# A change to a kernel

A Trainium2 kernel in raw Bass. Each change is traced through the code before it is run; then its result is given, and at the end why.

## The inputs

From the reference program:

~~~python
kernel_name = 'mk_adaln_d2_jaxref_r8_4f40ed'
~~~

The reference program's inputs, by name, type and shape:

~~~text
L0_attn_x: float32 [16, 512, 128]
L0_attn_w_attn: float32 [128, 384]
L0_attn_w_proj: float32 [128, 128]
L0_ffn_W_r: float32 [128, 128]
L0_ffn_W_k: float32 [128, 128]
L0_ffn_W_v: float32 [128, 128]
L0_ffn_mu_r: float32 [128]
L0_ffn_mu_k: float32 [128]
L0_c: float32 [16, 128]
L0_wmod: float32 [128, 768]
L1_attn_Wq: float32 [128, 128]
L1_attn_Wk: float32 [128, 128]
L1_attn_Wv: float32 [128, 128]
L1_attn_Wg: float32 [128, 128]
L1_attn_Wo: float32 [128, 128]
L1_attn_gn_w: float32 [128]
L1_attn_gn_b: float32 [128]
L1_ffn_Wqkv: float32 [384, 128]
L1_ffn_bqkv: float32 [384]
L1_ffn_Wo: float32 [128, 128]
L1_ffn_bo: float32 [128]
L1_ffn_g1: float32 [128]
L1_ffn_be1: float32 [128]
L1_ffn_g2: float32 [128]
L1_ffn_be2: float32 [128]
L1_ffn_Wg: float32 [8, 128]
L1_ffn_W1: float32 [8, 128, 512]
L1_ffn_b1: float32 [8, 512]
L1_ffn_W2: float32 [8, 512, 128]
L1_ffn_b2: float32 [8, 128]
L1_c: float32 [16, 128]
L1_wmod: float32 [128, 768]
~~~

## The kernel

This version passes the check below. Parts that the changes do not touch are left out, as marked.

~~~python
from contextlib import ExitStack
import concourse.bass as bass
from concourse import mybir
F32 = mybir.dt.float32
I32 = mybir.dt.int32
U32 = mybir.dt.uint32
ALU = mybir.AluOpType
ACT = mybir.ActivationFunctionType
AX = mybir.AxisListType
B, T, C = 16, 512, 128
P = 128
TPB = T // P
NT = B * TPB
H, D = 16, 8
# ... lines 15 to 18 left out
E, DF = 8, 512
FC = DF // P
SLOTS = 71
CAP = B * T + P
TO, RS, MR, XO, GO = P, P + 1, P + 2, P + 3, 2 * P + 3
# ... lines 24 to 30 left out
def wait(e, sem, value):
    if isinstance(value, int) and value <= 0:
        return
    e.wait_ge(sem, value)
def prologue(nc, A, K):
    with ExitStack() as ctx:
        sb = lambda n, s, d=F32: ctx.enter_context(nc.sbuf_tensor(n, s, d))
        sem = lambda n: ctx.enter_context(nc.semaphore(n))
# ... lines 39 to 41 left out
        raw = sb("raw", [P, 12, P])
# ... lines 43 to 53 left out
        mod_ps, mod_done, gate_done = sem("mod_ps"), sem("mod_done"), sem("gate_done")
# ... lines 55 to 57 left out
        bo_ps, vrep, zset, stats = sem("bo_ps"), sem("vrep"), sem("zset"), sem("stats0")
# ... lines 59 to 70 left out
        with nc.Block() as block:
            @block.sync
            def _(sp):
# ... lines 74 to 85 left out
            def _(act):
# ... lines 87 to 114 left out
            def _(pe):
# ... lines 116 to 154 left out
            def _(pool):
# ... lines 156 to 162 left out
            def _(v):
                count = [0]
                def link(ins):
                    count[0] += 1
                    ins.then_inc(chain, 1)
                    v.wait_ge(chain, count[0])
# ... lines 169 to 174 left out
                def x_stats(n):
                    if n % 16 == 0:
                        v.wait_ge(K.x_in[n // 16], 16)
                    tile_stats(v, K, K.X, n, stats)
# ... lines 179 to 203 left out
def finish_stats_vector(v, K, var_ready, std_ready, rstd_ready, part=0, n=slice(0, NT)):
# ... lines 205 to 219 left out
def finish_stats_scalar(act, K, var_ready, std_ready, rstd_ready, part=0, n=slice(0, NT)):
# ... lines 221 to 223 left out
def tile_stats(v, K, x, n, done):
    v.bn_stats(K.bn[:, ds(n, 1), :].rearrange("p a f -> p (a f)"), x[:, ds(n, 1), :].rearrange("p a f -> p (a f)"))\
     .then_inc(done, 1)
def attention(nc, A, K, layer):
# ... lines 228 to 231 left out
    with ExitStack() as ctx:
        sb = lambda n, s, d=F32: ctx.enter_context(nc.sbuf_tensor(f"a{layer}_{n}", s, d))
        sem = lambda n: ctx.enter_context(nc.semaphore(f"a{layer}_{n}"))
# ... lines 235 to 263 left out
        var_ready, std_ready, rstd_ready = sem("var"), sem("std"), sem("rstd")
        half_done, tab_in = sem("half_done"), sem("tab_in")
        xn_ready, xn_T, hT_ready = sem("xn_ready"), sem("xn_T"), sem("hT_ready")
        qkv_ps, v_ready, e_ready, qk_ready = sem("qkv_ps"), sem("v_ready"), sem("e_ready"), sem("qk_ready")
        ones_set, relu_done = sem("ones_set"), sem("relu_done")
# ... lines 269 to 274 left out
        aff_done, sq_done, var_done, sd_done = sem("aff_done"), sem("sq_done"), sem("var_done"), sem("sd_done")
# ... lines 276 to 288 left out
        def act_normalise(act, b, t):
            wait(act, xn_T, 4 * b - 3 + t)
            act.activation(xn[:, t, :], tile(K.X, 4 * b + t), ACT.Identity, bias=column(K.nmr, 4 * b + t),
                           scale=column(K.rstd, 4 * b + t)).then_inc(xn_ready, 1)
# ... lines 293 to 298 left out
        def act_modulate(act, b):
# ... lines 300 to 303 left out
            act.activation(hT[:, :], pT[:, :], ACT.Identity, bias=column(K.mod[:, sh, :], b),
                           scale=column(K.mod[:, scl, :], b)).then_inc(hT_ready, 1)
# ... lines 306 to 416 left out
        def act_yT(act, b, t):
# ... lines 418 to 422 left out
            else:
                wait(act, yT_ready, m)
                act.activation(yaff[:, :], pI[:, YT:YT + P], ACT.Identity, bias=K.cols[:, GN_B:GN_B + 1],
                               scale=K.cols[:, GN_W:GN_W + 1]).then_inc(aff_done, 1)
# ... lines 427 to 453 left out
        def vec_sum(v, b, t):
# ... lines 455 to 457 left out
            rows = D
            if t > 0:
                v.wait_ge(inter_ready, 3 * b + t)
                rows = D + 1
# ... lines 462 to 530 left out
        def act_batch(act, b, half, last=False, more=True):
# ... lines 532 to 553 left out
        def vec_batch(v, b, last=False):
            for t in range(TPB):
                before, out, done = near(b, t, -1), near(b, t, -3), near(b, t, -4)
# ... lines 557 to 578 left out
        def pool_batch(pool, b, half, last=False):
# ... lines 580 to 588 left out
        with nc.Block() as block:
            @block.tensor
            def _(pe):
# ... lines 592 to 611 left out
            def _(act):
# ... lines 613 to 639 left out
            def _(v):
# ... lines 641 to 669 left out
            def _(pool):
# ... lines 671 to 684 left out
            def _(sp):
# ... lines 686 to 697 left out
                if layer == 1:
                    by_batch = A["xs"].rearrange("(t p b) f -> b p t f", p=P, t=TPB)
                    by_group = A["xs"].rearrange("(g n p) f -> g p n f", p=P, n=4)
                    with sp.Fori(0, B - 1) as b:
                        sp.wait_ge(x_done, 4 * b + 4)
                        sp.dma_start(by_batch[ds(b, 1), :, :, :].rearrange("o p t f -> (o p) t f"),
                                     K.X[:, ds(4 * b, 4), :]).then_inc(x_out, 16)
                    for t in range(TPB):
                        sp.wait_ge(x_done, 4 * (B - 1) + t + 1)
                        sp.dma_start(by_batch[B - 1, :, t, :], K.X[:, 4 * (B - 1) + t, :]).then_inc(x_out, 16)
                        if t == 0:
                            sp.wait_ge(x_out, 16 * B)
                            for g in range(4):
                                sp.dma_start(K.X[:, 4 * g:4 * g + 4, :], by_group[g]).then_inc(x_back, 16)
# ... lines 712 to 714 left out
def token_shift_ffn(nc, A, K):
    with ExitStack() as ctx:
        sb = lambda n, s, d=F32: ctx.enter_context(nc.sbuf_tensor(f"f_{n}", s, d))
        sem = lambda n: ctx.enter_context(nc.semaphore(f"f_{n}"))
# ... lines 719 to 723 left out
        var_ready, std_ready, rstd_ready = sem("var"), sem("std"), sem("rstd")
# ... lines 725 to 738 left out
        def act_normalise(act, b):
            for t in range(TPB):
                wait(act, xn_T, 4 * b - 3 + t)
                act.activation(xn[:, t, :], K.X[:, ds(4 * b + t, 1), :].rearrange("p a f -> p (a f)"), ACT.Identity,
                               bias=K.nmr[:, ds(4 * b + t, 1)], scale=K.rstd[:, ds(4 * b + t, 1)]).then_inc(xn_ready, 1)
        def act_h(act, b, p):
            act.wait_ge(xn_T, 4 * b + 4)
            wait(act, xr_ready, b - 1)
            act.activation(h[:, p, 1:T + 1], pT[p][:, :], ACT.Identity, bias=K.mod[:, SB0, ds(b, 1)],
                           scale=K.mod[:, CB0, ds(b, 1)]).then_inc(h_ready, 1)
# ... lines 749 to 758 left out
        def vec_mix(v, b, p):
            v.wait_ge(d_ready, b + 1)
            wait(v, k_ps, b - 1)
            v.scalar_tensor_tensor(out=xk[:, p, :], in0=d[:, p, :], scalar=K.cols[:, MU_K:MU_K + 1],
                                   in1=h[:, p, 0:T], op0=ALU.mult, op1=ALU.add).then_inc(xk_ready, 1)
            wait(v, r_ps, b - 1)
            v.scalar_tensor_tensor(out=xr[:, p, :], in0=d[:, p, :], scalar=K.cols[:, MU_R:MU_R + 1],
                                   in1=h[:, p, 0:T], op0=ALU.mult, op1=ALU.add).then_inc(xr_ready, 1)
# ... lines 767 to 795 left out
        def vec_gate(v, b, p):
# ... lines 797 to 799 left out
            v.tensor_tensor(vm[:, p, :], pV[p][:, :], sg[:, p, :], ALU.mult).then_inc(vm_ready, 1)
        def vec_stats(v, b):
            for t in range(TPB):
                tile_stats(v, K, K.X, 4 * b + t, bn_done)
        def vec_residual(v, b, p):
            v.wait_ge(vm_ready, b + 1)
            x = K.X[:, ds(4 * b, 4), :].rearrange("p a f -> p (a f)")
            v.tensor_tensor(x, vm[:, p, :], x, ALU.add).then_inc(x_done, 1)
        def pe_rows(pe):
            pe.wait_ge(prep_set, 2)
            for e in range(E):
                at = 32 * (e % 4)
                pe.matmul(pV[e // 4][at:at + 32, :], be1[:, 0:32], K.w1[:, e, 0:DF], start=True, stop=True,
# ... lines 813 to 819 left out
        def pe_columns(pe):
# ... lines 821 to 829 left out
            for i, w in enumerate((W_FQ, W_FK, W_FV)):
                mm = pe.matmul(bias_ps[i], K.W[:, w, :], bo_col[:, :], start=True, stop=True)
            mm.then_inc(prep_ps, 1)
        def vec_columns(v):
# ... lines 834 to 838 left out
            v.tensor_copy(K.c8[:, :], c8_ps).then_inc(prep_done, 1)
            for i, to in enumerate((BQ, BK)):
                v.tensor_tensor(K.cols[:, to:to + 1], K.cols[:, to:to + 1], bias_ps[i][:, 0:1], ALU.subtract).then_inc(prep_done, 1)
            v.tensor_scalar(K.cols[:, BVO:BVO + 1], bias_ps[2][:, 0:1], -1.0, None, ALU.mult).then_inc(prep_done, 1)
# ... lines 843 to 866 left out
        def act_step(act, s, p):
# ... lines 868 to 887 left out
        def run(e, step, between=None):
            step(e, 0, 0)
            if between:
                between(e)
            step(e, 1, 1)
            with e.Fori(1, B // 2 - 2) as i:
                step(e, 2 * i, 0)
                step(e, 2 * i + 1, 1)
            for s in range(B - 4, B + 1):
                step(e, s, s % 2)
        with nc.Block() as block:
            @block.tensor
            def _(pe):
# ... lines 901 to 904 left out
                run(pe, pe_step, between=pe_router)
            @block.scalar
            def _(act):
                finish_stats_scalar(act, K, var_ready, std_ready, rstd_ready)
# ... lines 909 to 913 left out
                run(act, act_step)
            @block.vector
            def _(v):
                v.memset(h[:, :, 0:1], 0.0).then_inc(col_zero, 1)
                finish_stats_vector(v, K, var_ready, std_ready, rstd_ready)
# ... lines 919 to 921 left out
                run(v, vec_step, between=vec_router)
# ... lines 923 to 925 left out
            def _(pool):
                pool.tensor_copy(be1[:, :], K.cols[:, BE1:BE1 + 1].to_broadcast([P, P])).then_inc(prep_set, 1)
                pool.tensor_scalar(wg1[:, :], K.wg8[:, :], K.cols[:, G1:G1 + 1], None, ALU.mult).then_inc(prep_set, 1)
                b2 = K.w1[:, :, DF + FC:]
                pool.wait_ge(rstd_ready, 2)
                pool.tensor_tensor(b2, b2, K.rows[:, 1, :].unsqueeze(1).to_broadcast([P, E, P]), ALU.add).then_inc(b2_done, 1)
                pool.tensor_tensor(K.tab[:, 0, :], K.tab[:, 0, :], K.bo[:, :], ALU.add).then_inc(b2_done, 1)
                pool.wait_ge(col_zero, 1)
                pool_diff(pool, 0, 0)
                run(pool, pool_step)
            @block.sync
            def _(sp):
# ... lines 938 to 940 left out
def attend_and_route(nc, A, K, slot_row, expert):
    G = NT // 4
    UG, RG, VG = 7, 6, 5
    with ExitStack() as ctx:
        sb = lambda n, s, d=F32: ctx.enter_context(nc.sbuf_tensor(f"m_{n}", s, d))
        sem = lambda n: ctx.enter_context(nc.semaphore(f"m_{n}"))
        pb = lambda n: ctx.enter_context(nc.psum_tensor(f"m_{n}", [P, 512], F32))
        pT, pq, pk, pS, pO = (pb(n) for n in ("pT", "pq", "pk", "pS", "pO"))
        rows_ps = ctx.enter_context(nc.psum_tensor("m_rows_ps", [P, 3 * 512], F32))
        four = lambda at: rows_ps[:, at:at + 4 * PE_].rearrange("p (t f) -> p t f", f=PE_)
# ... lines 951 to 957 stand in the diff
        kc, kx = sb("kc", [P, 2, 4 * P]), K.kx
        v_ = sb("v", [P, VG, 4, PE_])
        sm, ex, pn = (sb(n, [P, 16, 32]) for n in ("sm", "ex", "pn"))
        mx, sm_sum = sb("mx", [P, 16]), sb("sum", [P, 16])
        mask = sb("mask", [2, P + 32], mybir.dt.bfloat16)
        pc, ax = sb("pc", [P, 2, 16, 32]), K.ax
        oT = sb("oT", [P, 4 * P])
        x_in = [sem(f"x_in{g}") for g in range(G)]
        stats, var_ready, std_ready, rstd_ready = sem("stats"), sem("var"), sem("std"), sem("rstd")
# ... lines 967 to 972 left out
        o_ps, oT_ready, w_ps, u_ready, bn_done = sem("o_ps"), sem("oT_ready"), sem("w_ps"), sem("u_ready"), sem("bn_done")
        gate_done, xb_ready, mask_ready, lg_ready = sem("gate_done"), sem("xb_ready"), sem("mask_ready"), sem("lg_ready")
        before, ones, steps = (sb(n, [P, P]) for n in ("before", "ones", "steps"))
        tie, caps, ids = sb("tie", [P, E]), sb("caps", [P, E]), sb("ids", [P, NT])
        c8, ubn = K.c8, sb("ubn", [P, 4, 6])
        uln, umv, pick, raw = sb("uln", [P, 8]), sb("umv", [P, 16, 2]), sb("pick", [P, 8, E]), sb("raw", [P, 16, E])
        gb = sb("gb", [P, P])
        best, posf = sb("best", [P, 8]), sb("posf", [P, 8])
        hot, upto, reset = (sb(n, [P, E, 9]) for n in ("hot", "upto", "reset"))
        dest = sb("dest", [P, 2, 8], U32)
        filled, count_, fill, ends, spare = (K.X[:, 7, E * i:E * i + E] for i in range(5))
        fill_i, fill_t, pad_at = (sb(n, [P, E], I32) for n in ("fill_i", "fill_t", "pad_at"))
        beyond = K.X[:, 0:5, :].rearrange("p a f -> p (a f)")[:, 0:SLOTS * E].rearrange("p (j e) -> p j e", e=E)
        pad = K.X[:, 8:12, :].rearrange("p a f -> p (a f)")[:, 0:ROW]
        expf, jump = K.X[:, 5, 0:SLOTS], K.X[:, 6, 0:SLOTS]
        scaled = sem("scaled")
        tab_in = sem("tab_in")
        ln_ready, uln_ready = sem("ln"), sem("uln")
        chain, hot_ready, pos_ps, pos_read, dest_ready = (sem("chain"), sem("hot_ready"), sem("pos_ps"), sem("pos_read"),
# ... lines 992 to 1014 stand in the diff
            v.wait_ge(var_ready, 5 * part + 2)
            v.scalar_tensor_tensor(out=K.std[:, n], in0=K.diff[:, n], scalar=P / 4.0, in1=K.diff[:, n],
                                   op0=ALU.mult, op1=ALU.mult).then_inc(var_ready, 1)
# ... lines 1018 to 1029 stand in the diff
        def pool_scale(pool, g):
            pool.wait_ge(xn_ready, 4 * g + 4)
            wait(pool, h_T, g - UG + 1)
            wait(pool, u_ready, g - UG + 1)
            pool.tensor_tensor(U[:, held(g), :], xn[:, :, :], over(K.tab[:, 1, :]), ALU.mult).then_inc(h1_ready, 1)
        def pool_h(pool, g):
            pool.wait_ge(h1_ready, g + 1)
            pool.tensor_tensor(U[:, held(g), :], U[:, held(g), :], over(K.tab[:, 0, :]), ALU.add).then_inc(h_ready, 1)
        def pool_xb(pool, g):
            pool.wait_ge(xn_ready, 4 * g + 4)
            pool.wait_ge(gate_done, 1)
            x = K.X[:, ds(4 * g, 4), :]
            pool.tensor_tensor(x, x, over(gb[:, :]), ALU.add).then_inc(xb_ready, 1)
# ... lines 1043 to 1058 left out
        def pe_v(pe, g):
            wait(pe, u_ready, g - 3)
            wait(pe, lg_ready, g - 3)
            wait(pe, pos_read, (g - 5) // 2)
# ... lines 1063 to 1066 left out
        def act_q(act, g):
            act.wait_ge(q_ps, g + 1)
            wait(act, s_ps, g - 1)
            act.activation(qT[:, g % 2, :], pq[:, :], ACT.Identity, bias=K.cols[:, BQ:BQ + 1]).then_inc(q_ready, 1)
        def act_k(act, g):
# ... lines 1072 to 1074 left out
            act.activation(kc[:, g % 2, :], pk[:, :], ACT.Identity, bias=K.cols[:, BK:BK + 1]).then_inc(kc_ready, 1)
        def sp_kx(sp, g):
            sp.wait_ge(kc_ready, g + 1)
            wait(sp, s_ps, g - 1)
            for hd in range(FH):
                rows = slice(32 * hd, 32 * hd + 32)
                sp.dma_start(kx[rows, g % 2, hd, :], kc[rows, g % 2, :]).then_inc(kx_in[g % 2], 16)
        def act_v(act, g):
            act.wait_ge(v_ps, g + 1)
            wait(act, o_ps, g - VG + 1)
            wait(act, lg_ready, g - VG + 1)
            act.activation(v_[:, g % VG, :, :], pv, ACT.Copy).then_inc(v_ready, 1)
        def pe_scores(pe, g):
# ... lines 1088 to 1091 left out
            pe.matmul(pS[:, :], mask[:, 0:P], mask[:, P:].unsqueeze(1).to_broadcast([2, 16, 32]), start=True, stop=False,
# ... lines 1093 to 1095 left out
            for t in range(4):
                for c in range(4):
                    at = t * P + 32 * c
                    mm = pe.matmul(pS[32 * c:32 * c + 32, t * P:(t + 1) * P].rearrange("p (h s) -> p h s", h=FH),
                                   qT[:, g % 2, at:at + 32], kx[:, g % 2, :, at:at + 32], start=False, stop=True,
                                   skip_group_check=True)
            mm.then_inc(s_ps, 1)
        def vec_max(v, g):
            v.wait_ge(s_ps, g + 1)
            v.tensor_reduce(mx[:, :], pS[:, :].rearrange("p (a s) -> p a s", s=32), AX.X, ALU.max).then_inc(mx_ready, 1)
        def vec_shift(v, g):
            v.wait_ge(mx_ready, g + 1)
            wait(v, ex_ready, g)
            v.tensor_tensor(sm[:, :, :], pS[:, :].rearrange("p (a s) -> p a s", s=32),
                            mx[:, :].unsqueeze(2).to_broadcast([P, 16, 32]), ALU.subtract).then_inc(sm_ready, 1)
        def act_exp(act, g):
            act.wait_ge(sm_ready, g + 1)
            wait(act, pn_ready, g)
            act.activation(flat(ex), flat(sm), ACT.Exp, scale=float(FD) ** -0.5).then_inc(ex_ready, 1)
        def vec_total(v, g):
            v.wait_ge(ex_ready, g + 1)
            wait(v, rc_ready, g)
            v.tensor_reduce(sm_sum[:, :], ex[:, :, :], AX.X, ALU.add).then_inc(sum_ready, 1)
# ... lines 1119 to 1124 left out
        def vec_probs(v, g):
            v.wait_ge(rc_ready, g + 1)
            wait(v, pc_ready, g)
            v.tensor_tensor(pn[:, :, :], ex[:, :, :], rc.unsqueeze(2).to_broadcast([P, 16, 32]),
                            ALU.mult).then_inc(pn_ready, 1)
# ... lines 1130 to 1134 left out
        def sp_ax(sp, g):
            sp.wait_ge(pc_ready, g + 1)
            wait(sp, o_ps, g - 1)
            for c in range(4):
                rows = slice(32 * c, 32 * c + 32)
                sp.dma_start(ax[rows, g % 2, c, :], pc[rows, g % 2, :, :].rearrange("p a s -> p (a s)"))\
                  .then_inc(ax_in[g % 2], 16)
        def pe_values(pe, g):
# ... lines 1143 to 1145 left out
            for t in range(4):
                for hd in range(FH):
                    at = t * P + 32 * hd
                    mm = pe.matmul(pO[32 * hd:32 * hd + 32, t * P:(t + 1) * P].rearrange("p (c s) -> p c s", c=4),
                                   v_[:, g % VG, t, 32 * hd:32 * hd + 32], ax[:, g % 2, :, at:at + 32],
                                   start=True, stop=True, skip_group_check=True)
            mm.then_inc(o_ps, 1)
        def act_o(act, g):
            act.wait_ge(o_ps, g + 1)
            wait(act, w_ps, g)
            act.activation(oT[:, :], pO[:, :], ACT.Identity, bias=K.cols[:, BVO:BVO + 1]).then_inc(oT_ready, 1)
        def pe_out(pe, g):
            pe.wait_ge(oT_ready, g + 1)
            pe.wait_ge(v_ready, min(g + 4, G))
            wait(pe, u_ready, g)
            wait(pe, lg_ready, g)
            for t in range(4):
                mm = pe.matmul(pU[:, t, :], oT[:, t * P:(t + 1) * P], K.wo[:, :], start=True, stop=True)
            mm.then_inc(w_ps, 1)
        def vec_u(v, g):
            v.wait_ge(w_ps, g + 1)
            v.wait_ge(h_ready, g + 1)
            if g >= RG:
                v.wait_ge(rows_out[g % RG], 64 * (g // RG))
            v.tensor_tensor(S[:, ring(g), 0:P], pU[:, :, 0:P], U[:, held(g), :], ALU.add).then_inc(u_ready, 1)
        def vec_logits(v, g):
            v.wait_ge(w_ps, g + 1)
            v.wait_ge(v_ready, g + 1)
            wait(v, hot_ready, g // 2 - 1)
            v.tensor_tensor(raw[:, 4 * (g % 4):4 * (g % 4) + 4, :], pU[:, :, P:], v_[:, g % VG, :, P:], ALU.add)\
             .then_inc(lg_ready, 1)
        def vec_stats(v, g):
            v.wait_ge(u_ready, g + 1)
            wait(v, var_done, 4 * g)
            for t in range(4):
                v.bn_stats(ubn[:, t, :], S[:, 4 * (g % RG) + t, 0:P]).then_inc(bn_done, 1)
            v.tensor_copy(S[:, ring(g), TO], ids[:, 4 * g:4 * g + 4]).then_inc(place_done, 1)
        def vec_var(v, g):
            v.wait_ge(bn_done, 4 * g + 4)
            wait(v, uln_ready, g // 2 - 1)
            wait(v, mr_done, g // 2 - 1)
# ... lines 1187 to 1245 stand in the diff
                .then_inc(rows_out[g % RG], 16)
        def act_scale_w1(act, e):
            act.activation(K.w1[:, e, 0:DF], K.w1[:, e, 0:DF], ACT.Identity, scale=K.cols[:, G1:G1 + 1]).then_inc(scaled, 1)
        def there(g):
            return 0 <= g < G
        def pe_step(pe, s):
            if there(s):
                pe_scores(pe, s)
            if there(s + 2):
                pe_qk(pe, s + 2)
                pe_v(pe, s + 2)
            if there(s - 1):
                pe_values(pe, s - 1)
            if there(s + 3):
# ... lines 1260 to 1267 stand in the diff
            if there(s + 2):
                act_q(act, s + 2)
                act_k(act, s + 2)
            if there(s):
# ... lines 1272 to 1309 stand in the diff
                    pool_row(pool, s - 5, 0)
                pool.wait_ge(s_ps, min(s + 1, G))
                if there(s + 3):
                    pool_xb(pool, s + 3)
                if there(s - 5):
# ... lines 1315 to 1321 stand in the diff
                pool_row(pool, s - 5, 0)
            if there(s + 4):
                pool_scale(pool, s + 4)
            if there(s - 5):
                pool_row(pool, s - 5, 1)
            if there(s + 4):
                pool_h(pool, s + 4)
            if there(s - 5):
                pool_row(pool, s - 5, 2)
# ... lines 1331 to 1334 left out
        def even(g):
            return there(g) and g % 2 == 0
        def run(e, step, before={}):
            for s in range(-4, G + 5):
                if s in before:
                    before[s]()
                step(e, s)
        with nc.Block() as block:
            @block.sync
            def _(sp):
                xs = A["xs"].rearrange("(g n p) f -> g p n f", p=P, n=4)
                for g in range(4, G):
                    sp.dma_start(K.X[:, 4 * g:4 * g + 4, :], xs[g]).then_inc(x_in[g], 16)
                sp.dma_start(before[:, :], A["k_before"]).then_inc(tab_in, 16)
                sp.dma_start(caps[:, :], A["k_caps"]).then_inc(tab_in, 16)
                sp.dma_start(steps[:, :], A["k_steps"]).then_inc(tab_in, 16)
                sp.dma_start(tie[:, :], A["k_tie"]).then_inc(tab_in, 16)
                sp.dma_start(ids[:, :], A["k_ids"]).then_inc(tab_in, 16)
                def sp_xb(sp, g):
                    sp.wait_ge(xb_ready, g + 1)
                    if g >= RG:
                        sp.wait_ge(rows_out[g % RG], 64 * (g // RG))
                    sp.dma_start(S[:, ring(g), XO:GO], K.X[:, 4 * g:4 * g + 4, :]).then_inc(xb_in[g % RG], 16)
# ... lines 1358 to 1361 left out
                        sp_xb(sp, s - 2)
                    if there(s):
                        sp_ax(sp, s)
                run(sp, sp_step)
                sp.wait_ge(pads_ready, 3)
                for e in range(0, E, 2):
                    write_pad(sp, e)
                sp.wait_ge(pads_out, 16 * (E + SLOTS - NT))
                sp.wait_ge(tab_in, 5 * 16)
# ... lines 1371 to 1383 stand in the diff
            @block.vector
            def _(v):
                count = [0]
                def link(ins):
# ... lines 1388 to 1412 stand in the diff
                    v.memset(pad, 0.0).then_inc(pads_ready, 1)
# ... lines 1414 to 1420 stand in the diff
                link(v.scalar_tensor_tensor(out=count_, in0=caps[:, :], scalar=-float(P), in1=filled,
                                            op0=ALU.mult, op1=ALU.add))
                link(v.tensor_scalar(fill_i[:, :], count_, float(P - 1), None, ALU.add))
                link(v.tensor_scalar(fill_t[:, :], fill_i[:, :], 7, 7, ALU.logical_shift_right, ALU.logical_shift_left))
                link(v.tensor_copy(fill, fill_t[:, :]))
                link(v.tensor_tensor_scan(ends, ones[:, 0:E], fill, 0.0, ALU.mult, ALU.add))
                link(v.tensor_scalar(spare, fill, -1.0, float(CAP), ALU.mult, ALU.add))
                link(v.tensor_tensor(beyond, ends.unsqueeze(1).to_broadcast([P, SLOTS, E]),
                                     steps[:, 0:SLOTS].unsqueeze(2).to_broadcast([P, SLOTS, E]), ALU.is_le))
                link(v.tensor_reduce(expf, beyond, AX.X, ALU.add))
                link(v.tensor_scalar(expf, expf, float(E - 1), None, ALU.min))
                link(v.tensor_copy(expert[:, :], expf))
                link(v.tensor_tensor(beyond, beyond, spare.unsqueeze(1).to_broadcast([P, SLOTS, E]),
                                     ALU.mult))
                link(v.tensor_reduce(jump, beyond, AX.X, ALU.add))
                link(v.tensor_tensor(slot_row[:, :], jump, steps[:, 0:SLOTS], ALU.add))
            @block.gpsimd
            def _(pool):
                pool.tensor_copy(mask[:, :], K.mask[:, :]).then_inc(mask_ready, 1)
                pool.memset(ones[:, :], 1.0).then_inc(ones_set, 1)
                run(pool, pool_step)
                for i in range(RG):
                    pool.wait_ge(rows_out[i], 64 * ((G - 1 - i) // RG + 1))
def run_experts(nc, A, K, slot_row, expert, out):
    ROWS = 20
    with ExitStack() as ctx:
        sb = lambda n, s, d=F32: ctx.enter_context(nc.sbuf_tensor(f"x_{n}", s, d))
        sem = lambda n: ctx.enter_context(nc.semaphore(f"x_{n}"))
# ... lines 1449 to 1451 left out
        place = sb("place", [P, SLOTS], U32)
# ... lines 1453 to 1462 left out
        half = FC // 2 * P
# ... lines 1464 to 1468 left out
        def sp_rows(sp, j):
            at = sp.value_load(slot_row[0:1, j:j + 1], min_val=0, max_val=E * CAP + P * (SLOTS - NT - 1))
# ... lines 1471 to 1474 left out
            sp.dma_start(yl[:, j % ROWS, :], A["ys"][ds(at, P), :]).then_inc(y_in[j % ROWS], 16)
        def act_yn(act, j):
# ... lines 1477 to 1480 left out
            act.activation(yn[:, j % 6, :], yl[:, r, 0:P], ACT.Identity, bias=yl[:, r, MR:MR + 1],
                           scale=yl[:, r, RS:RS + 1]).then_inc(yn_ready, 1)
# ... lines 1483 to 1497 left out
        def vec_yg(v, j):
            v.wait_ge(yn_ready, j + 1)
            wait(v, u_ready, j - 3)
            v.tensor_tensor(yb[:, j % 4, :], yn[:, j % 6, :], K.rows[:, 0, :], ALU.mult).then_inc(yg_ready, 1)
# ... lines 1502 to 1514 left out
        def act_h(act, j):
            act.wait_ge(h_ps, j + 1)
            wait(act, z_ps, j - 1)
            for c in range(2):
                a = act.activation(hT[:, j % 2, c * P:(c + 1) * P], pA[j % 2][:, c * P:(c + 1) * P], ACT.Relu,
                                   bias=w1[:, j % 4, DF + c:DF + c + 1])
            a.then_inc(h_act, 1)
        def vec_h(v, j):
            v.wait_ge(h_ps, j + 1)
            wait(v, z_ps, j - 1)
            for c in range(2):
                a = v.tensor_scalar(hT[:, j % 2, half + c * P:half + (c + 1) * P], pB[j % 2][:, c * P:(c + 1) * P],
# ... lines 1527 to 1545 left out
        def vec_mv(v, r):
            v.wait_ge(bn_ready, min(4 * r + 4, SLOTS))
            wait(v, sd_ready, r - 1)
            wait(v, tm_ready, 4 * (r - 1))
            for s in range(min(4, SLOTS - 4 * r)):
                v.bn_aggr(mv[:, r % 2, s, :], bn[:, s, :]).then_inc(mv_ready, 1)
        def act_sd(act, r):
            act.wait_ge(mv_ready, min(4 * r + 4, SLOTS))
            wait(act, rs_ready, r)
            act.activation(sd[:, :], mv[:, r % 2, :, 1], ACT.Sqrt, bias=K.eps[:, 0:1]).then_inc(sd_ready, 1)
# ... lines 1556 to 1559 left out
        def vec_tm(v, j):
            r, s = j // 4, j % 4
            v.wait_ge(mv_ready, min(4 * r + 4, SLOTS))
            y_arrived(v, j)
            wait(v, o_ready, j - 1)
            v.scalar_tensor_tensor(out=tm[:, j % 2, :], in0=u[:, j % 8, :], scalar=mv[:, r % 2, s, 0:1],
                                   in1=yl[:, j % ROWS, GO:], op0=ALU.subtract, op1=ALU.mult).then_inc(tm_ready, 1)
        def vec_o(v, j):
# ... lines 1568 to 1572 left out
            v.scalar_tensor_tensor(out=o[:, s, :], in0=tm[:, j % 2, :], scalar=rs[:, r % 2, s:s + 1],
                                   in1=yl[:, j % ROWS, XO:GO], op0=ALU.mult, op1=ALU.add).then_inc(o_ready, 1)
        def pool_places(pool, r):
            n, at = min(4, SLOTS - 4 * r), 4 * r % ROWS
            for j in range(4 * r, 4 * r + n):
                y_arrived(pool, j)
            pool.tensor_copy(place[:, 4 * r:4 * r + n], yl[:, at:at + n, TO]).then_inc(place_ready, 1)
# ... lines 1580 to 1585 left out
        with nc.Block() as block:
            @block.gpsimd
            def _(pool):
# ... lines 1589 to 1593 left out
                for s in range(4):
                    pool.wait_ge(z_out[s], 16 * ((SLOTS + 3 - s) // 4))
            @block.sync
            def _(sp):
# ... lines 1598 to 1600 left out
            def _(pe):
# ... lines 1602 to 1612 left out
            def _(act):
# ... lines 1614 to 1633 left out
            def _(v):
# ... lines 1635 to 1697 left out
    K = Kept()
    with ExitStack() as ctx:
        sb = lambda n, s, d=F32: ctx.enter_context(nc.sbuf_tensor(n, s, d))
        sem = lambda n: ctx.enter_context(nc.semaphore(n))
        K.X = sb("X", [P, NT, P])
        K.bn, K.diff, K.var, K.std = sb("bn", [P, NT, 6]), sb("diff", [P, NT]), sb("var", [P, NT]), sb("std", [P, NT])
        K.rstd, K.nmr, K.eps = sb("rstd", [P, NT]), sb("nmr", [P, NT]), sb("eps", [P, 1])
        K.ident, K.utri = sb("ident", [P, P]), sb("utri", [P, P])
        K.W = sb("W", [P, 11, P])
        K.wg8, K.cols, K.mod, K.tab = sb("wg8", [P, E]), sb("cols", [P, 10]), sb("mod", [P, 6, B]), sb("tab", [P, 3, P])
        K.gw = sb("gw", [P, P])
        K.bo, K.rows, K.mask = sb("bo", [P, P]), sb("rows", [P, 4, P]), sb("mask", [2, P + 32])
        K.kx, K.ax = sb("kx", [P, 2, FH, 4 * P]), sb("ax", [P, 2, 4, 4 * P])
        K.wv, K.wo, K.c8 = sb("wv", [P, PE_]), sb("wo", [P, PE_]), sb("c8", [P, E])
        K.w1, K.w2 = sb("w1", [P, E, DF + FC + P]), sb("w2", [P, E, FC, P])
        K.x_in = [sem(f"x_in{g}") for g in range(4)]
# ... lines 1714 to 1727 left out
def clear_semaphores(nc):
    released = sorted(nc.released_uncleared_semaphores)
    with nc.Block() as block:
        @block.gpsimd
        def _(pool):
# ... lines 1733 to 1756 left out
~~~

## The check

Each version is built for the chip and then run in the instruction-level simulator with its race detector on. The run must end, and the outputs must be finite and agree with the reference within bounds. A version can fail by a data race, a semaphore race, a deadlock, NaN or inf, wrong values, a read of memory that it has not written, or a refusal by the build. The simulator fills memory that was never written with NaN and refuses most reads of bytes that still belong to an earlier tile.

## Change 1, to the kernel above

~~~diff
--- before.py
+++ after.py
@@ -951,7 +951,10 @@
         pv, pU = four(512 - 3 * PE_), four(1024 - PE_)
         pos, sums = rows_ps[:, 0:8 * E].rearrange("p (e n) -> p e n", e=E), rows_ps[:, 8 * E:9 * E]
         rc, lg, first = pS[:, 0:16], pS[:, 64:64 + 8 * E].rearrange("p (n e) -> p n e", e=E), pS[:, 128:136]
-        half = lambda r: slice(8 * (r % 2), 8 * (r % 2) + 8)
+        unit = lambda g: g // 2 if g < G - 2 else g - G // 2 + 1
+        groups = lambda r: [2 * r, 2 * r + 1] if r < G // 2 - 1 else [r + G // 2 - 1]
+        tiles = lambda r: 4 * len(groups(r))
+        span = lambda r, n: slice(4 * (groups(r)[0] % n), 4 * (groups(r)[0] % n) + tiles(r))
         xn = sb("xn", [P, 4, P])
         U, S = sb("U", [P, 4 * UG, P]), sb("S", [P, 4 * RG, ROW])
         hT, qT = sb("hT", [P, 4 * P]), sb("qT", [P, 2, 4 * P])
@@ -992,23 +995,25 @@
                                                           sem("dest_ready"))
         var_done, place_done, rstd_done, mr_done, sum_ps = (sem("var_done"), sem("place_done"), sem("rstd_done"),
                                                             sem("mr_done"), sem("sum_ps"))
-        ones_set, gate_in, pads_out, pads_ready = sem("ones_set"), sem("gate_in"), sem("pads_out"), sem("pads_ready")
+        ones_set, pads_out, pads_ready = sem("ones_set"), sem("pads_out"), sem("pads_ready")
+        gate_in = [sem(f"gate_in{i}") for i in range(RG)]
         xb_in, rows_out = [sem(f"xb_in{i}") for i in range(RG)], [sem(f"rows_out{i}") for i in range(RG)]
         flat = lambda t: t[:, :, :].rearrange("p a b -> p (a b)")
         over = lambda row: row.unsqueeze(1).to_broadcast([P, 4, P])
-        by_e = lambda t: t.unsqueeze(2).to_broadcast([P, 8, E])
+        by_e = lambda t, n: t.unsqueeze(2).to_broadcast([P, n, E])
         ring = lambda g: slice(4 * (g % RG), 4 * (g % RG) + 4)
-        pair = lambda r: slice(8 * (r % (RG // 2)), 8 * (r % (RG // 2)) + 8)
+        pair = lambda r: span(r, RG)
+        half = lambda r: span(r, 4)
         held = lambda g: slice(4 * (g % UG), 4 * (g % UG) + 4)
-        PARTS = [(-3, 2, 4), (-2, 4, 6), (1, 6, 10), (4, 10, 16)]
-        x_groups = {-3: [2, 3], -2: [4, 5], -1: [6, 7], 0: [8], 1: [9], 2: [10, 11], 3: [12, 13], 4: [14, 15]}
+        PARTS = {-4: (0, 2, 4), -3: (1, 4, 6), -1: (2, 6, 10), 3: (3, 10, 16)}
+        x_groups = {-4: [2, 3], -3: [4, 5], -2: [6, 7], -1: [8, 9], 1: [10, 11], 2: [12, 13], 3: [14, 15]}
+        part_of = lambda k: (PARTS[k][0], slice(4 * PARTS[k][1], 4 * PARTS[k][2]))
         def act_stats(act, part, n):
             act.wait_ge(var_ready, 5 * part + 4)
             act.activation(K.std[:, n], K.var[:, n], ACT.Ln, bias=K.eps[:, 0:1], scale=1.0 / P).then_inc(ln_ready, 1)
             act.wait_ge(ln_ready, part + 1)
             act.activation(K.rstd[:, n], K.std[:, n], ACT.Exp, scale=-0.5).then_inc(std_ready, 1)
-            act.wait_ge(rstd_ready, part + 1)
-        def vec_x_stats(v, part, n):
+        def vec_x_var(v, part, n):
             mean0, m20, mean1, m21 = (K.bn[:, n, i] for i in (1, 2, 4, 5))
             v.tensor_tensor(K.diff[:, n], mean0, mean1, ALU.subtract).then_inc(var_ready, 1)
             v.tensor_tensor(K.var[:, n], m20, m21, ALU.add).then_inc(var_ready, 1)
@@ -1018,12 +1023,14 @@
             v.wait_ge(var_ready, 5 * part + 3)
             v.tensor_tensor(K.var[:, n], K.var[:, n], K.std[:, n], ALU.add).then_inc(var_ready, 1)
             v.tensor_tensor(K.diff[:, n], mean0, mean1, ALU.add).then_inc(var_ready, 1)
+        def vec_x_offset(v, part, n):
             v.wait_ge(std_ready, part + 1)
             v.wait_ge(var_ready, 5 * part + 5)
             v.scalar_tensor_tensor(out=K.nmr[:, n], in0=K.diff[:, n], scalar=-0.5, in1=K.rstd[:, n],
                                    op0=ALU.mult, op1=ALU.mult).then_inc(rstd_ready, 1)
         def act_xn(act, g):
             wait(act, h1_ready, g)
+            wait(act, rstd_ready, sum(1 for _, lo, hi in PARTS.values() if g >= lo))
             for t in range(4):
                 act.activation(xn[:, t, :], K.X[:, ds(4 * g + t, 1), :].rearrange("p a f -> p (a f)"), ACT.Identity,
                                bias=K.nmr[:, ds(4 * g + t, 1)], scale=K.rstd[:, ds(4 * g + t, 1)]).then_inc(xn_ready, 1)
@@ -1187,59 +1194,67 @@
             for t in range(4):
                 v.bn_aggr(umv[:, 4 * (g % 4) + t, :], ubn[:, t, :]).then_inc(var_done, 1)
         def act_rstd(act, r):
-            act.wait_ge(var_done, 8 * r + 8)
-            act.activation(uln[:, :], umv[:, half(r), 1], ACT.Ln, bias=K.eps[:, 0:1]).then_inc(uln_ready, 1)
+            n = tiles(r)
+            act.wait_ge(var_done, 4 * groups(r)[-1] + 4)
+            wait(act, rstd_done, r)
+            act.activation(uln[:, 0:n], umv[:, half(r), 1], ACT.Ln, bias=K.eps[:, 0:1]).then_inc(uln_ready, 1)
             act.wait_ge(uln_ready, r + 1)
-            act.activation(S[:, pair(r), RS], uln[:, :], ACT.Exp, scale=-0.5).then_inc(rstd_done, 1)
+            act.activation(S[:, pair(r), RS], uln[:, 0:n], ACT.Exp, scale=-0.5).then_inc(rstd_done, 1)
         def vec_choose(v, link, r):
-            ties = tie[:, :].unsqueeze(1).to_broadcast([P, 8, E])
-            v.wait_ge(lg_ready, 2 * r + 2)
+            n = tiles(r)
+            ties = tie[:, :].unsqueeze(1).to_broadcast([P, n, E])
+            lgn, mine = lg[:, 0:n, :], hot[:, :, 1:1 + n].rearrange("p e n -> p n e")
+            v.wait_ge(lg_ready, groups(r)[-1] + 1)
             v.wait_ge(rstd_done, r + 1)
             wait(v, pos_ps, r)
             v.wait_ge(sm_ready, min(2 * r + 5, G))
+            if r == G // 2 - 1:
+                link(v.memset(hot[:, :, 5:9], 0.0))
             v.scalar_tensor_tensor(out=S[:, pair(r), MR], in0=umv[:, half(r), 0], scalar=-1.0, in1=S[:, pair(r), RS],
                                    op0=ALU.mult, op1=ALU.mult).then_inc(mr_done, 1)
-            link(v.tensor_tensor(lg, raw[:, half(r), :], by_e(S[:, pair(r), RS]), ALU.mult))
-            link(v.tensor_tensor(lg, lg, c8[:, :].unsqueeze(1).to_broadcast([P, 8, E]), ALU.add))
-            link(v.tensor_reduce(best[:, :], lg, AX.X, ALU.max))
-            link(v.tensor_tensor(lg, lg, by_e(best[:, :]), ALU.is_ge))
-            link(v.tensor_tensor(lg, lg, ties, ALU.mult))
-            link(v.tensor_reduce(first, lg, AX.X, ALU.max))
-            link(v.tensor_tensor(hot[:, :, 1:9].rearrange("p e n -> p n e"), ties, by_e(first), ALU.is_equal))
+            link(v.tensor_tensor(lgn, raw[:, half(r), :], by_e(S[:, pair(r), RS], n), ALU.mult))
+            link(v.tensor_tensor(lgn, lgn, c8[:, :].unsqueeze(1).to_broadcast([P, n, E]), ALU.add))
+            link(v.tensor_reduce(best[:, 0:n], lgn, AX.X, ALU.max))
+            link(v.tensor_tensor(lgn, lgn, by_e(best[:, 0:n], n), ALU.is_ge))
+            link(v.tensor_tensor(lgn, lgn, ties, ALU.mult))
+            link(v.tensor_reduce(first[:, 0:n], lgn, AX.X, ALU.max))
+            link(v.tensor_tensor(mine, ties, by_e(first[:, 0:n], n), ALU.is_equal))
             v.tensor_tensor_scan(upto[:, :, :].rearrange("p e n -> p (e n)"), reset[:, :, :].rearrange("p e n -> p (e n)"),
                                  hot[:, :, :].rearrange("p e n -> p (e n)"), 0.0, ALU.mult, ALU.add).then_inc(hot_ready, 1)
         def pe_rank(pe, r):
             pe.wait_ge(hot_ready, r + 1)
+            wait(pe, pos_read, r)
             if r == 0:
                 pe.wait_ge(tab_in, 5 * 16)
                 pe.wait_ge(ones_set, 1)
             pe.matmul(pos, before[:, :], hot[:, :, 1:9], start=True, stop=False)
             pe.matmul(pos, ones[:, :], upto[:, :, 0:8], start=False, stop=True).then_inc(pos_ps, 1)
         def vec_dest(v, link, r):
+            n, at = tiles(r), 4 * (groups(r)[0] % 2)
             v.wait_ge(pos_ps, r + 1)
             wait(v, hot_ready, r + 1)
-            v.tensor_tensor(pick[:, :, :], pos.rearrange("p e n -> p n e"), hot[:, :, 1:9].rearrange("p e n -> p n e"), ALU.mult)\
-             .then_inc(pos_read, 1)
+            v.tensor_tensor(pick[:, 0:n, :], pos[:, :, 0:n].rearrange("p e n -> p n e"),
+                            hot[:, :, 1:1 + n].rearrange("p e n -> p n e"), ALU.mult).then_inc(pos_read, 1)
             v.wait_ge(pos_read, r + 1)
-            link(v.tensor_reduce(posf[:, :], pick[:, :, :], AX.X, ALU.add))
-            if r >= 2:
-                for g in (2 * r - 4, 2 * r - 3):
-                    v.wait_ge(rows_out[g % RG], 64 * (g // RG + 1))
-            v.tensor_copy(dest[:, r % 2, :], posf[:, :]).then_inc(dest_ready, 1)
-            if r < G // 2 - 1:
+            link(v.tensor_reduce(posf[:, 0:n], pick[:, 0:n, :], AX.X, ALU.add))
+            for g in groups(r):
+                if g >= 4:
+                    v.wait_ge(rows_out[(g - 4) % RG], 64 * ((g - 4) // RG + 1))
+            v.tensor_copy(dest[:, groups(r)[0] // 2 % 2, at:at + n], posf[:, 0:n]).then_inc(dest_ready, 1)
+            if r < G // 2:
                 link(v.tensor_copy(hot[:, :, 0], upto[:, :, 8]))
         def write_pad(q, e):
             at = q.value_load(pad_at[0:1, e:e + 1], min_val=0, max_val=E * CAP - P)
             q.dma_start(A["ys"][ds(at, P), :], pad).then_inc(pads_out, 16)
         def pool_row(pool, g, t):
             if t == 0:
-                pool.wait_ge(dest_ready, g // 2 + 1)
+                pool.wait_ge(dest_ready, unit(g) + 1)
                 pool.wait_ge(place_done, g + 1)
-                pool.wait_ge(rstd_done, g // 2 + 1)
-                pool.wait_ge(mr_done, g // 2 + 1)
+                pool.wait_ge(rstd_done, unit(g) + 1)
+                pool.wait_ge(mr_done, unit(g) + 1)
                 pool.wait_ge(u_ready, g + 1)
                 pool.wait_ge(xb_in[g % RG], 16 * (g // RG + 1))
-                pool.wait_ge(gate_in, 16)
+                pool.wait_ge(gate_in[g % RG], 16)
             at = 4 * (g % 2) + t
             pool.indirect_dma_start(out=A["ys"], out_offset=bass.IndirectOffsetOnAxis(ap=dest[:, g // 2 % 2, at:at + 1], axis=0),
                                     in_=S[:, 4 * (g % RG) + t, :], in_offset=None, bounds_check=E * CAP - 1, oob_is_err=False)\
@@ -1260,8 +1275,10 @@
                 pe_T(pe, s + 3)
             if there(s - 1):
                 pe_out(pe, s - 1)
-            if even(s - 4):
+            if even(s - 4) and s < G:
                 pe_rank(pe, (s - 4) // 2)
+            if G - 1 <= s <= G + 1:
+                pe_rank(pe, s - 9)
         def act_step(act, s):
             if there(s + 4):
                 act_xn(act, s + 4)
@@ -1272,38 +1289,62 @@
                 act_exp(act, s)
             if there(s + 2):
                 act_v(act, s + 2)
+            if s == G - 1 or s == G:
+                act_rstd(act, s - 9)
             if there(s - 1):
                 act_o(act, s - 1)
             if there(s + 3):
                 act_hT(act, s + 3)
-            if even(s - 3):
+            if s in PARTS:
+                act_stats(act, *part_of(s))
+            if even(s - 3) and s < G - 1:
                 act_rstd(act, (s - 3) // 2)
+            if s == G + 1:
+                act_rstd(act, s - 9)
             if 0 <= s < E:
                 act_scale_w1(act, s)
-            if s == 0:
-                act.dma_start(S[:, :, GO:], K.gw[:, :].unsqueeze(1).to_broadcast([P, 4 * RG, P])).then_inc(gate_in, 16)
-            if 0 < s <= SLOTS - NT:
-                at = E * CAP + P * (s - 1)
+            if 0 <= s < RG:
+                act.dma_start(S[:, ring(s), GO:], K.gw[:, :].unsqueeze(1).to_broadcast([P, 4, P])).then_inc(gate_in[s], 16)
+            if 0 <= s - RG < SLOTS - NT:
+                at = E * CAP + P * (s - RG)
                 act.dma_start(A["ys"][at:at + P, :], A["k_pad"]).then_inc(pads_out, 16)
+        def x_stats(v, s):
+            for g in x_groups.get(s, []):
+                if g >= 4:
+                    v.wait_ge(x_in[g], 16)
+                for n in range(4 * g, 4 * g + 4):
+                    tile_stats(v, K, K.X, n, stats)
         def vec_step(v, s, link):
             if there(s - 2):
                 vec_u(v, s - 2)
                 vec_logits(v, s - 2)
                 vec_stats(v, s - 2)
-            if even(s - 5):
+            if even(s - 5) and s < G:
                 vec_dest(v, link, (s - 5) // 2)
             if there(s):
                 vec_max(v, s)
                 vec_shift(v, s)
             if there(s - 2):
                 vec_var(v, s - 2)
-            if even(s - 4):
+            x_stats(v, s)
+            if s in PARTS:
+                v.wait_ge(stats, 4 * (PARTS[s][2] - 2))
+                vec_x_var(v, *part_of(s))
+            if even(s - 4) and s < G:
                 vec_choose(v, link, (s - 4) // 2)
             if there(s):
                 vec_total(v, s)
                 vec_reciprocal(v, s)
                 vec_probs(v, s)
                 vec_transpose(v, s)
+            if s in PARTS:
+                vec_x_offset(v, *part_of(s))
+            if s == G or s == G + 1:
+                vec_dest(v, link, s - 10)
+            if G - 1 <= s <= G + 1:
+                vec_choose(v, link, s - 9)
+            if s == G + 1:
+                vec_dest(v, link, s - 9)
         def pool_step(pool, s):
             if s >= G - 4:
                 if there(s - 5):
@@ -1315,7 +1356,7 @@
                     pool_row(pool, s - 5, 1)
                     pool.wait_ge(o_ps, min(s, G))
                     pool_row(pool, s - 5, 2)
-                    pool.wait_ge(w_ps, min(s, G))
+                    pool.wait_ge(w_ps, min(s, G - 1))
                     pool_row(pool, s - 5, 3)
                 return
             if there(s - 5):
@@ -1371,13 +1412,12 @@
             @block.tensor
             def _(pe):
                 run(pe, pe_step)
-                pe.wait_ge(pos_read, 8)
+                pe.wait_ge(pos_read, 9)
                 pe.matmul(sums, ones[:, :], upto[:, :, 8], start=True, stop=True).then_inc(sum_ps, 1)
             @block.scalar
             def _(act):
                 act.preload_act_table_set("natural_log_exp_and_others")
-                run(act, act_step, before={k: lambda part=part, lo=lo, hi=hi: act_stats(act, part, slice(4 * lo, 4 * hi))
-                    for part, (k, lo, hi) in enumerate(PARTS)})
+                run(act, act_step)
                 act.wait_ge(pads_ready, 3)
                 for e in range(1, E, 2):
                     write_pad(act, e)
@@ -1388,25 +1428,12 @@
                     count[0] += 1
                     ins.then_inc(chain, 1)
                     v.wait_ge(chain, count[0])
-                def x_stats(k):
-                    for g in x_groups.get(k, []):
-                        if g >= 4:
-                            v.wait_ge(x_in[g], 16)
-                        for n in range(4 * g, 4 * g + 4):
-                            tile_stats(v, K, K.X, n, stats)
-                    for part, (at, lo, hi) in enumerate(PARTS):
-                        if at == k:
-                            v.wait_ge(stats, 4 * (hi - 2))
-                            vec_x_stats(v, part, slice(4 * lo, 4 * hi))
-                def before_step(k):
-                    x_stats(k)
-                    if k == -4:
-                        v.tensor_tensor(gb[:, :], K.rows[:, 3, :], K.tab[:, 2, :], ALU.mult).then_inc(gate_done, 1)
-                    if k == 3:
-                        v.wait_ge(tab_in, 5 * 16)
-                        link(v.memset(reset[:, :, :], 1.0))
-                        link(v.memset(reset[:, :, 0:1], 0.0))
-                        link(v.tensor_copy(hot[:, :, 0], caps[:, :]))
+                v.tensor_tensor(gb[:, :], K.rows[:, 3, :], K.tab[:, 2, :], ALU.mult).then_inc(gate_done, 1)
+                def set_tables():
+                    v.wait_ge(tab_in, 5 * 16)
+                    link(v.memset(reset[:, :, :], 1.0))
+                    link(v.memset(reset[:, :, 0:1], 0.0))
+                    link(v.tensor_copy(hot[:, :, 0], caps[:, :]))
                 def after_step(k):
                     for g in range(3):
                         v.wait_ge(xb_in[g], 16)
@@ -1414,7 +1441,7 @@
                     v.wait_ge(pads_ready, 1)
                     v.memset(pad[:, TO:TO + 1], float(B * T)).then_inc(pads_ready, 1)
                 run(v, lambda v, s: vec_step(v, s, link),
-                    before={**{k: lambda k=k: before_step(k) for k in range(-4, 6)}, 12: lambda: after_step(12)})
+                    before={0: set_tables, 12: lambda: after_step(12)})
                 v.wait_ge(sum_ps, 1)
                 link(v.tensor_copy(filled, sums))
                 v.tensor_copy(pad_at[:, :], filled).then_inc(pads_ready, 1)
~~~

### Trace

1. The diff, hunk by hunk.
 - Layout helpers: `unit`, `groups`, `tiles`, `span` replace the fixed eight-tile `half`. `pair` and `half` become spans.
 - Semaphores: `gate_in` becomes six. `by_e` takes a count. `PARTS` and `x_groups` are re-timed.
 - Statistics: `vec_x_stats` splits into `vec_x_var` and `vec_x_offset`. `act_stats` loses its `rstd_ready` wait and `act_xn` gains one.
 - `act_rstd`, `vec_choose`, `vec_dest`: variable width n over `uln`, `umv`, `hot`, `pick`, `posf`, `dest`, and `lg`/`first` in the `pS` bank; `pe_rank` gains a `pos_read` wait and `pool_row` waits by `unit(g)`.
 - Step functions: units 6, 7 and 8 are placed by hand. The gate DMA is split, and the pad DMAs move to s=6..12.
 - Pool: `w_ps` wait capped at G-1.
 - PE tail: `pos_read` 9. The vector prelude is rearranged.

2. Units. G=16. `groups(r)` is [2r,2r+1] for r=0..6, then [14] and [15]. `unit(13)`=6, `unit(14)`=14-8+1=7, `unit(15)`=8. Rank runs at s=4,6..14 (r=0..5), then s=15,16,17 (r=6,7,8). Rstd runs at s=3,5..13, then 15,16,17. Choose runs at 4..14, then 15,16,17. Dest runs at 5..15, then 16, 17, and again at the end of 17. Each unit is issued exactly once on each engine.

3. Slices. `half(0)`=0:8, `half(1)`=8:16, `half(7)`=8:12, `half(8)`=12:16. `vec_var` writes at 4*(g%4), so group 14 is at 8 and group 15 at 12. `pair(7)`: 14%6=2 gives 8:12. `pair(8)` gives 12:16. Both match `ring`. For dest, unit 7 writes plane 1 at 0:4 and unit 8 writes plane 1 at 4:8. Pool reads `dest[:, g//2 % 2, 4*(g%2)+t]`, the same cells.

4. Does the early statistics chain leave `act_xn` reading unwritten `nmr`? Groups 0 and 1 wait for nothing, as these columns belong to no part here in either version. Group 2 at s=-2 waits for 1 (vector s=-4), group 4 at s=0 for 2 (s=-3), group 6 at s=2 for 3 (s=-1), group 10 at s=6 for 4 (s=3). The `stats` totals at those parts are 8, 16, 32 and 56, equal to 4*(hi-2). The offset increment follows `std_ready`, so the wait also covers `rstd`.

5. Can the split chain lock? At s=3 vector issues `vec_x_var`, then `vec_total(3)` needing `ex_ready` 4, then `vec_x_offset` needing `std_ready` 4. ScalarE issues `act_exp(3)` first, then `act_o(2)` and `act_hT(6)`, then `act_stats`. `act_o(2)` needs group 2's values and `w_ps` 2, and `act_hT(6)` needs a transpose from PE step 3. Nothing there depends on the offset. `K.var`, `K.std` and `K.diff` are disjoint column ranges per part. `ln_ready` part+1 orders Ln before Exp.

6. Does `pool_xb` overwrite `K.X` before its statistics are taken? It waits for `xn_ready` 4g+4, each `act_xn` of groups 2 and up follows `rstd_ready`, and that follows `stats`. Ordered.

7. `uln` reuse: unit r's Ln writes while unit r-1's Exp could still read. `wait(act, rstd_done, r)` closes it. For `umv`, `vec_var(14)` overwrites group 10 (unit 5) and waits for `uln_ready` 6 and `mr_done` 6. These come from act s=13 and vector s=14. `raw` has the same form with `hot_ready` 6.

8. Half-width units: do stale hot columns spoil the sums? At r=7, `link(v.memset(hot[:, :, 5:9], 0.0))` runs after `pos_ps` 7, so rank 6 has read `hot`; dest(6) read it earlier on vector and its semaphore was waited for. The scan then carries tile 4's total to column 8. Unit 8 again writes only 1:5, and 5:9 stays zero. The carry into `hot[:, :, 0]` is now copied for r<8: dest(5) at s=15, dest(6) at 16 and dest(7) at 17 each precede the next choose. Unit 8's `upto[:, :, 8]` is the final count, read after `pos_read` 9, the exact number of picks.

9. Tail by hand, s=15. PE: scores(15), values(14), out(14), rank(6), which needs `hot_ready` 7 and `pos_read` 6. Vector: u(13), logits, stats, dest(5) (`pos_ps` 6 from PE s=14), max, shift(15), var(13), choose(6). Choose(6) needs `lg_ready` 14, `rstd_done` 7, `pos_ps` 6 and `sm_ready` min(17,16)=16. ScalarE: exp(15), then rstd(6) on `var_done` 56, then act_o(14). No cycle: max(15) and shift(15), ahead of `var(13)`, need scores(15) and `ex_ready` 15, and neither of these needs rstd(6).

10. s=16. Vector: u(14) on `w_ps` 15, var(14), dest(6), choose(7). Dest(6) waits `pos_ps` 7 and rows of groups 8 and 9, issued by pool at s=13 and 14. ScalarE: rstd(7) on `var_done` 60, before act_o(15). PE: values(15), out(15) on `oT_ready` 16 and `u_ready` 15, rank(7) on `hot_ready` 8 and `pos_read` 7. u(14) does not need out(15), so the chain advances.

11. s=17. Vector: u(15) on `w_ps` 16, var(15), dest(7) (`pos_ps` 8, rows of group 10), choose(8) on `rstd_done` 9 with `var_done` 64 met, dest(8) on `pos_ps` 9 and rows of group 11. Pool issues group 11 at s=16 needing `dest_ready` 6, `o_ps` 16 and `w_ps` 15, none behind dest(8). Group 14 at s=19 needs `dest_ready` 8, group 15 at s=20 needs 9. The loop reaches s=20.

12. PSUM banks. `pos` shares bank 0 with `pv`. PE_ is P+E=136 from the slices 0:P and P:. Rank follows `pe_out`, whose `v_ready` wait at min(g+4,G) means `act_v` has finished; at s=15 that is 16. The added `wait(pe, pos_read, r)` keeps rank off a vector read in progress. The Trainium skill's PSUM page says two engines on one bank and quadrant collide, so this matters. `pU` starts at 888, in bank 1. Choose(6) at s=15 writes `pS` after shift 15, and no scores(16) exists. The waits of `pe_scores` are left out, but choose(0..5) keep their places.

13. Gate DMA. s=0..5 fills ring s, columns GO:, and `pool_row` waits `gate_in[g % RG]` 16; every semaphore has one DMA. The DMA page states that the full 16 means all data landed. Pads s=6..12 give seven, so `pads_out` still totals 16*15.

14. Prelude. `gb` is computed once before the run. `set_tables` at s=0 waits `tab_in` 80 before any choose and before `ids` is read at s=2. SP issues those five loads first, so no lock. The pool `w_ps` cap only loosens pacing; row data is guarded by `pool_row`'s own waits.

15. Operands: `lgn` and `first` supply one PSUM input per instruction, and shapes [P,n,E] agree for n=4 and n=8. Five extra semaphores cannot be totalled from the printed lines, but the growth is small.

16. The riskiest new access is the memset and reuse of `hot` in the half-width units at s=16 and 17. `wait(v, pos_ps, r)`, with dest(r-1) ahead of it, closes it. No count, slice or order traced above fails, so the forecast is a pass, with residual doubt on the omitted waits.

Verdict before the run: it passes the check (chance of passing: 85 in 100).

### Result

The version passed the check.

## Why change 1 passed

A near version failed with a semaphore race:

~~~text
SemaphoreRace: Pool (I-8632) waits for semaphore $141 m_gate_in >= 16, which can be met by Activation (I-7039) (incremented it to 16) and also by Activation (I-7150) (incremented it to 80): on hardware the wait may pass after either.
~~~

From that version to this one:

~~~diff
--- before.py
+++ after.py
@@ -996,5 +996,6 @@
         var_done, place_done, rstd_done, mr_done, sum_ps = (sem("var_done"), sem("place_done"), sem("rstd_done"),
                                                             sem("mr_done"), sem("sum_ps"))
-        ones_set, gate_in, pads_out, pads_ready = sem("ones_set"), sem("gate_in"), sem("pads_out"), sem("pads_ready")
+        ones_set, pads_out, pads_ready = sem("ones_set"), sem("pads_out"), sem("pads_ready")
+        gate_in = [sem(f"gate_in{i}") for i in range(RG)]
         xb_in, rows_out = [sem(f"xb_in{i}") for i in range(RG)], [sem(f"rows_out{i}") for i in range(RG)]
         flat = lambda t: t[:, :, :].rearrange("p a b -> p (a b)")
@@ -1254,5 +1255,5 @@
                 pool.wait_ge(u_ready, g + 1)
                 pool.wait_ge(xb_in[g % RG], 16 * (g // RG + 1))
-                pool.wait_ge(gate_in, 16 * min(g + 1, RG))
+                pool.wait_ge(gate_in[g % RG], 16)
             at = 4 * (g % 2) + t
             pool.indirect_dma_start(out=A["ys"], out_offset=bass.IndirectOffsetOnAxis(ap=dest[:, g // 2 % 2, at:at + 1], axis=0),
@@ -1299,10 +1300,10 @@
             if even(s - 3) and s < G - 1:
                 act_rstd(act, (s - 3) // 2)
-            if s > G:
+            if s == G + 1:
                 act_rstd(act, s - 9)
             if 0 <= s < E:
                 act_scale_w1(act, s)
             if 0 <= s < RG:
-                act.dma_start(S[:, ring(s), GO:], K.gw[:, :].unsqueeze(1).to_broadcast([P, 4, P])).then_inc(gate_in, 16)
+                act.dma_start(S[:, ring(s), GO:], K.gw[:, :].unsqueeze(1).to_broadcast([P, 4, P])).then_inc(gate_in[s], 16)
             if 0 <= s - RG < SLOTS - NT:
                 at = E * CAP + P * (s - RG)
~~~

The change turns one gate load, `if s == 0`, into six, each filling `S[:, ring(s), GO:]` for s=0 to 5, while `pool_row` still reads those columns. This is where it could most easily break. The near version put all six on one `gate_in` and waited `16 * min(g + 1, RG)`. Its message says Pool's wait for 16 can be met by an Activation increment to 16 and also by one to 80. That is the first and the fifth completion, since 80 = 5 × 16.

The rule behind the message, for DMA increments like these: an increment that a wait does not count must be ordered after the wait or after the increments that the wait counts. The DMA page of the Trainium skill gives the hardware ground: engines finish independently, so a later DMA's early increments can fill an earlier DMA's count.

Here `gate_in[s]` receives one DMA, and `pool.wait_ge(gate_in[g % RG], 16)` names the load for the same ring slot. Group 6 reuses slot 0, whose gate columns need no second load. In the kernel before the change, one DMA was the only increment, so 16 was unambiguous.

The near version also ran `act_rstd` for `s > G`. At s=18 that asks `var_done` for 68, but only 64 increments exist: likely a hang, which the message does not report. `s == G + 1` stops at unit 8.

The trace in hindsight. The forecast was right. Step 13 decided it: one DMA per `gate_in[s]`, and the full 16 read by the matching ring slot. Step 2 covers the other differing line, since unit 8 is the last `act_rstd`. The recount agrees: `stats` 8, 16, 32, 56; `var_done` 56, 60, 64; seven pads; `pads_out` 240; `pos_read` 9.

Step 12 leaned on left-out waits of `pe_scores` and inferred `PE_`. Step 5 leaned on the unprinted body of `act_hT`, and step 15 could not total the semaphores. The pass settles these for the check only: no race reported, no deadlock and no refusal by the build. It settles nothing about the chip.

To carry over. When one DMA is split into several that may be in flight together, check that each completion a wait does not count is ordered after the wait or after the completions that it counts; and when a loop's tail units are placed by hand, check that the condition stops at the last unit.
